# A change to a kernel

A Trainium2 kernel in raw Bass. Each change is traced through the code before it is run; then its result is given, and at the end why.

## The inputs

From the reference program:

~~~python
kernel_name = 'mk_decoder_preln_d1_seqx_r8_d90bc3'
~~~

The reference program's inputs, by name, type and shape:

~~~text
x: float32 [64, 64, 128]
ctx_1024: float32 [64, 64, 128]
L0_attn_W_DQ: float32 [128, 32]
L0_attn_b_DQ: float32 [32]
L0_attn_W_UQ: float32 [32, 1024]
L0_attn_b_UQ: float32 [1024]
L0_attn_W_DKV: float32 [128, 32]
L0_attn_b_DKV: float32 [32]
L0_attn_W_UK: float32 [32, 1024]
L0_attn_b_UK: float32 [1024]
L0_attn_W_UV: float32 [32, 1024]
L0_attn_b_UV: float32 [1024]
L0_attn_W_QR: float32 [32, 256]
L0_attn_b_QR: float32 [256]
L0_attn_W_KR: float32 [128, 32]
L0_attn_b_KR: float32 [32]
L0_attn_W_O: float32 [1024, 128]
L0_attn_b_O: float32 [128]
L0_xattn_Wg: float32 [128, 8]
L0_xattn_bg: float32 [8]
L0_xattn_W1: float32 [8, 128, 512]
L0_xattn_b1: float32 [8, 512]
L0_xattn_W2: float32 [8, 512, 128]
L0_xattn_b2: float32 [8, 128]
L0_ffn_gate_w: float32 [32, 128]
L0_ffn_gate_bias: float32 [32]
L0_ffn_w_gate: float32 [32, 64, 128]
L0_ffn_w_up: float32 [32, 64, 128]
L0_ffn_w_down: float32 [32, 128, 64]
L0_ffn_sh_gate: float32 [128, 128]
L0_ffn_sh_up: float32 [128, 128]
L0_ffn_sh_down: float32 [128, 128]
~~~

## The kernel

This version passes the check below. Parts that the changes do not touch are left out, as marked.

~~~python
import math
from contextlib import ExitStack
import concourse.bass as bass
from concourse import mybir
F32 = mybir.dt.float32
F32R = mybir.dt.float32r
U32 = mybir.dt.uint32
I32 = mybir.dt.int32
ALU = mybir.AluOpType
ACT = mybir.ActivationFunctionType
AX = mybir.AxisListType
ds = bass.ds
P = 128
T, D = 4096, 128
NT = T // P
ST = 512
NS = T // ST
TPS = ST // P
S = 64
SPT = P // S
H, DK, DC, DR = 8, 128, 32, 32
QR = DC + 1
KV = DC + DR
HP = H // 2
KR = S + QR
# ... lines 26 to 28 left out
NBK = (2 * T + E1 * (ST - 1)) // ST
NCB = NBK * FB
E2, I2 = 32, 64
NP2 = E2 // 2
NC2 = NP2 + 1
GR, GE, TOPG = 8, 4, 4
NG = NC2 // 4 * 3 + 1
NP = 6
FB2 = (0, 1, 4, 5)
# ... lines 38 to 52 stand in the diff
SM_SCALE = 1.0 / math.sqrt(DK + DR)
HUGE = 1e30
LAG1, NB1, RB1, WB, XB, BB = 4, 6, 4, 3, 3, 6
LAG2, RB2, CB2, TB2 = 3, 4, 10, 6
BEHIND, EARLY = 5, 5
SC = 4
BG = 2
NBG = NP2 // BG
SLOTS = dict(cmbA=-5, cmbB=-4, paggr=-3, prstd=-2, pnb=-1, pxn=0, pxT_ps=2, pxT=2, fxl=3, lg=4, lgS=4, back=5, sc=6, rt_a=7,
             rt_b=8, rt_c=9, rt_d=10, c_ps=14, cT=14, accS=8, tp=10, x2=12)
FIRST = dict(cmbB=4, paggr=4, pnb=5, pxn=7, pxT_ps=9, pxT=9, fxl=10, lg=12, lgS=12, back=13, sc=13, rt_a=13, rt_b=14, rt_c=15,
             rt_d=16, c_ps=18, cT=18)
def steps_at(i, p):
    steps = [(name, 1) for name, s in FIRST.items() if divmod(s, NC2) == (i, p)]
    return steps + [(name, j) for name, s in SLOTS.items() if name not in ("accS", "tp", "x2")
                    for j in [i + 1 if s >= 0 else i + 2] if s % NC2 == p and 2 <= j < NS]
def weighted_at():
    steps, done = {}, 0
    for n in range(NS * NC2):
        left = NS * NC2 - 1 - n
        last = max(1, done, n + 1 - min(BEHIND, left))
        steps[n], done = range(done, last), last
    assert done == NS * NC2
# ... lines 76 to 87 left out
def decoder_kernel(nc, x, ctx_in, W_DQ, b_DQ, W_UQ, b_UQ, W_DKV, b_DKV, W_UK, b_UK, W_UV, b_UV, W_QR, b_QR,
# ... lines 89 to 97 left out
    xs = nc.dram_tensor("x_sorted", (NBK * ST, D), F32, kind="Internal").ap()
# ... lines 99 to 101 left out
    with ExitStack() as stack:
# ... lines 103 to 105 left out
        bank = [stack.enter_context(nc.psum_tensor(f"bank{i}", [P, 512], F32)) for i in range(4)]
# ... lines 107 to 110 left out
        x_all = sb("x_all", [P, NT, D])
# ... lines 112 to 115 left out
        before = sb("before", [P, GR, GR])
# ... lines 117 to 128 left out
        with ExitStack() as outer:
# ... lines 130 to 133 left out
            obz, obb = (sb(n, [P, D]) for n in ("obz", "obb"))
# ... lines 135 to 137 left out
            bkv = sb("bkv", [2 * KV, 1])
# ... lines 139 to 162 left out
            wo_a = a("wo_a", [P, H, D])
# ... lines 164 to 177 left out
            xn = a("xn", [P, 2, TPS, D])
            xnh, xnl = (a(n, [P, ST], F32R) for n in ("xnh", "xnl"))
            cq = a("cq", [KR, 2, ST])
            kvS = a("kvS", [2 * KV, 2, ST], F32R)
            ckvD = a("ckvD", [DC, 2, TPS * SPT, 2, S])
            kst = a("kst", [KR, 2, HP, ST])
            smax, ssum, rden = (a(n, [P, NP, H, 1]) for n in ("smax", "ssum", "rden"))
            sm = a("sm", [P, NP, H * S])
            ph = a("ph", [P, H * S])
# ... lines 187 to 192 left out
        with ExitStack() as st:
# ... lines 194 to 196 left out
            xh, xl = (a(n, [P, 2, ST], F32R) for n in ("xh", "xl"))
# ... lines 198 to 233 left out
        s_rope, s_bias, s_wo = (sem(n) for n in ("rope_in", "head_biases_in", "wo_in"))
        s_xin = [sem(f"x_in{i}") for i in range(3)]
# ... lines 236 to 250 left out
        s_shift, s_exp1 = sem("router1_shifted"), sem("router1_exp")
        s_picked, s_rank, s_pos, s_eb = (
            sem(n) for n in ("router1_picked", "router1_ranks", "router1_positions", "block_experts"))
        s_rows, s_rowsS = sem("rows_spread"), sem("rows_read")
        s_hps, s_hqk, s_hv = (sem(n) for n in ("heads_transposed", "hq_and_hk", "hv"))
        s_gps, s_G, s_ops, s_N = (sem(n) for n in ("absorbed", "absorbed_read", "out_products", "out_products_read"))
# ... lines 257 to 263 stand in the diff
        F = {n: sem("f2_" + n) for n in (
            "up gate act rc t dn accS tp x2 cmb1 cmb bst pstat prstd pnb pxn pxT_ps fxh xT fxl lg lgS back sc cw c_ps cT "
            "chain").split()}
        s_cs = sem("c_rows_out")
        s_bc = [sem(f"c_broadcast{g}") for g in range(4)]
        s_out = sem("out_done")
# ... lines 270 to 286 left out
        def _(sp):
            def load_x(part):
                t = (slice(0, 8), slice(8, 16), slice(16, NT))[part]
                sp.dma_start(x_all[:, t, :], x_v[:, t, :]).then_inc(s_xin[part], 16)
            def load_ctx(i):
                sp.dma_start(ctxb[:, i, :, :], ctx_v[:, i * TPS:(i + 1) * TPS, :]).then_inc(s_ctx[i // 2], 16)
            for dst, w in ((wq_a, W_UQ), (wk_a, W_UK), (wv_a, W_UV)):
                sp.dma_start(dst[0:DC, :, :], w.rearrange("c (h k) -> c h k", h=H)).then_inc(s_heads, 16)
            load_x(0)
            sp.dma_start(wqr_a[0:DC, :, :], W_QR.rearrange("c (h r) -> c h r", h=H)).then_inc(s_rope, 16)
            sp.dma_start(wqr_a[DC:QR, :, :], b_QR.rearrange("(o h r) -> o h r", o=1, h=H)).then_inc(s_rope, 16)
# ... lines 298 to 311 stand in the diff
                         wraw[:, WB - 1, 0, :].unsqueeze(1).to_broadcast([P, NBK, F1])).then_inc(s_zero, 16)
            sp.wait_ge(s_eb, 1)
            def load_raw(g):
                if g == NG - 1:
                    for n, sh in enumerate((sh_gate, sh_up, sh_down)):
                        sp.dma_start(f2_raw(g)[:, n, :], sh).then_inc(s_late, 16)
# ... lines 318 to 323 left out
                sp.dma_start(dst, src).then_inc(s_late, 16)
            def load_expert(b):
                if b == WB - 1:
                    sp.wait_ge(s_zero, 16)
                if b >= WB:
                    sp.wait_ge(B["w1l"], b - WB + 1)
                    sp.wait_ge(B["w2l"], b - WB + 1)
                if b >= BB:
                    sp.wait_ge(B["yT"], b - BB + 1)
                e = sp.value_load(ebi[0:1, b:b + 1], min_val=0, max_val=E1 - 1)
                sp.dma_start(wraw[:, b % WB, 0, :].unsqueeze(1),
# ... lines 335 to 337 left out
                sp.dma_start(bcur[:, b % BB, :].unsqueeze(1), bT[:, ds(e, 1), :]).then_inc(s_w[b % WB], 16)
            def load_sorted(b):
                if b >= XB:
                    sp.wait_ge(B["xT_ps"], b - XB + 1)
                sp.dma_start(xg[:, b % XB, :, :], xs_v[b]).then_inc(s_xg[b % XB], 16)
            def store_sorted(b):
                sp.wait_ge(B["ysb"], b + 1)
                sp.dma_start(ys_v[b], ysb[:, b % 2, :, :]).then_inc(s_y[b % 2], 16)
            for b in range(WB):
                load_expert(b)
            for i in range(SC):
                sp.wait_ge(s_sc[i], NT // SC * 32)
# ... lines 350 to 362 left out
            def store_out(i):
                sp.wait_ge(F["x2"], i + 1)
                sp.dma_start(out_v[:, i * TPS:(i + 1) * TPS, :], x_all[:, i * TPS:(i + 1) * TPS, :]).then_inc(s_out, 16)
            def spread_c(j):
                sp.wait_ge(F["cT"], j + 1)
                for t in range(TPS):
                    sp.dma_start(cs[j][:, t * P:(t + 1) * P], cT[t * E2:(t + 1) * E2, :]).then_inc(s_cs, 16)
                sp.wait_ge(s_cs, 16 * TPS * (j + 1))
                rows = cs[j].rearrange("(k q) t -> q k t", q=2)
                for g in range(NBG):
                    at = slice(g * BG, (g + 1) * BG)
                    if j >= 1:
                        sp.wait_ge(F["t"], (j - 1) * NC2 + g * BG + 12)
                    before_it = j * NBG // 4 + g // 4
                    if before_it >= 1:
                        sp.wait_ge(s_bc[g % 4], 32 * before_it)
                    for q in range(2):
                        sp.dma_start(bcb[q * I2:(q + 1) * I2, at, :],
                                     rows[q:q + 1, at, :].to_broadcast([I2, BG, ST])).then_inc(s_bc[g % 4], 16)
# ... lines 382 to 388 left out
            sp.wait_ge(s_out, 16 * NS)
        @block.gpsimd
        def _(pool):
# ... lines 392 to 409 left out
            def rstd1(part):
                pool.wait_ge(s_stat, part + 1)
                t = slice(*PARTS[part])
                pool.tensor_tensor(mv1[:, t, 1], mv1[:, t, 1], mhalf[:, t], ALU.pow).then_inc(s_pow, 1)
# ... lines 414 to 437 left out
            def normalise_p(n):
                pool.wait_ge(A["rden"], n + 1)
                at = sm[:, n % NP, :].rearrange("p (h t) -> p h t", h=H)
                pool.tensor_tensor(at, at, rden[:, n % NP, :, :].to_broadcast([P, H, S]), ALU.mult)\
                    .then_inc(A["p"], 1)
            def rstd_pair(m):
                pool.wait_ge(A["eps"], m // 2 + 1)
                at = mva[:, (m - 1) % 8:(m - 1) % 8 + 2, 1]
                pool.tensor_tensor(at, at, mhalf[:, 0:2], ALU.pow).then_inc(A["rstd"], 1)
            def scatter(m):
                pool.wait_ge(A["xs"], m + 1)
# ... lines 449 to 451 left out
                for c in range(2):
                    pool.indirect_dma_start(out=xs, out_offset=bass.IndirectOffsetOnAxis(ap=posi[:, m, c:c + 1], axis=0),
                                            in_=xsb[:, m % SC, :], in_offset=None).then_inc(s_sc[m % SC], 16)
            def router1_positions():
                pool.wait_ge(s_cnt, 1)
                pool.wait_ge(s_base, 1)
                ch.done(pool.tensor_tensor(pa[:, :, :], pa[:, :, :], nbase[:, :].unsqueeze(2).to_broadcast([P, E1, NT]),
                                           ALU.add))
                for c, chosen in enumerate((pick, pick2)):
                    ch.done(pool.tensor_tensor(chosen[:, :, :], pa[:, :, :].rearrange("p e t -> p t e"),
                                               chosen[:, :, :], ALU.mult))
                    ch.done(pool.tensor_tensor(fold[:, :, :], chosen[:, :, 0:4], chosen[:, :, 4:8], ALU.add))
# ... lines 464 to 481 stand in the diff
            def w_high(b, part):
                if part == 0:
                    pool.wait_ge(s_w[b % WB], 48 * (b // WB + 1))
                if part == 0 and b >= 2:
                    pool.wait_ge(B["up"], FB * (b - 1))
                if part == 1 and b >= 2:
                    pool.wait_ge(B["dn"], FB * (b - 1))
                pool.tensor_scalar((W1h, W2h)[part][:, b % 2, :], wraw[:, b % WB, part, :], 1.0, 0.0, ALU.mult,
                                   ALU.add).then_inc(B[("w1h", "w2h")[part]], 1)
# ... lines 491 to 518 left out
            def rstd(j):
                pool.wait_ge(F["pstat"], j + 1)
                pool.tensor_tensor(mvp[:, :, 1], mvp[:, :, 1], meps[:, :], ALU.add).then_inc(F["prstd"], 1)
# ... lines 522 to 538 left out
        def _(act):
            def copy(dst, src):
                return act.activation(dst, src, ACT.Copy)
            for dst, b in ((wq_a, b_UQ), (wk_a, b_UK), (wv_a, b_UV)):
                act.dma_start(dst[DC:QR, :, :], b.rearrange("(o h k) -> o h k", o=1, h=H)).then_inc(s_heads, 16)
# ... lines 544 to 573 left out
            def out_absorbed():
                act.wait_ge(s_ops, 1)
                copy(Nov[:, :, :], bank[5][:, 0:2 * D].rearrange("p (k d) -> p k d", k=2))
                copy(obz[:, :], bank[5][:, 2 * D:3 * D]).then_inc(s_N, 1)
            def out_bias():
                act.wait_ge(s_ops, 2)
                copy(obb[:, :], bank[0][:, 3 * D:4 * D]).then_inc(s_N, 1)
            def normalise1(m, t):
                if m >= 2 and t == 0:
                    act.wait_ge(A["xT"], m - 1)
                at = m * TPS + t
                for part, (first, _) in enumerate(PARTS):
                    if at == first:
                        act.wait_ge(s_rstd1, part + 1)
                ins = act.activation(xn[:, m % 2, t, :], x_all[:, at, :], ACT.Identity, bias=nm1[:, at:at + 1],
                                     scale=mv1[:, at, 1:2])
                if t == TPS - 1:
                    ins.then_inc(A["xn"], 1)
            def head(name, m, part):
                q = m % 2
                if name == "xn":
                    normalise1(m, part)
                if name == "xh":
                    act.wait_ge(A["xT"], m + 1)
                    if m >= 1:
                        act.wait_ge(A["cq_ps"], m)
                    copy(xnh[:, :], bank[1][:, :]).then_inc(A["xh"], 1)
                if name == "kvS":
# ... lines 602 to 608 stand in the diff
                if name == "cqS":
                    act.wait_ge(A["cq_ps"], m + 1)
                    if m >= 2:
                        act.wait_ge(A["s_ps"], (m - 1) * TPS)
                    act.activation(cq[:, q, :], bank[3][0:KR, :], ACT.Identity, bias=bq[:, :]).then_inc(A["cq"], 1)
                if name == "kst":
                    act.wait_ge(A["k_ps"], m * HP + part + 1)
                    if m >= 2 and part == 0:
                        act.wait_ge(A["s_ps"], (m - 1) * TPS)
                    act.activation(kst[:, q, part, :], bank[2 + part % 2][0:KR, :], ACT.Identity,
                                   bias=kb[0:KR, part:part + 1]).then_inc(A["kst"], 1)
                if name == "vh":
                    act.wait_ge(A["v_ps"], m + 1)
                    if m == 0:
                        act.wait_ge(s_vzero, 1)
                    if m >= 2:
                        act.wait_ge(A["u_ps"], (m - 1) * TPS)
                    vp = bank[1][:, 0:TPS * SPT * DC].rearrange("p (b c) -> p b c", c=DC)
                    for j in range(2):
                        at = slice(j * S, (j + 1) * S)
                        ins = copy(vf[at, q, :, j, :], vp[at, :, :])
                    ins.then_inc(A["vh"], 1)
            def exponent(n):
                act.wait_ge(A["sm"], n + 1)
                at = sm[:, n % NP, :]
                act.activation(at, at, ACT.Exp, scale=SM_SCALE).then_inc(A["exp"], 1)
            def transposed_p(n):
                act.wait_ge(A["pT_ps"], n + 1)
                if n >= 1:
                    act.wait_ge(A["u_ps"], n)
                copy(ph[:, :], bank[6][:, :]).then_inc(A["ph"], 1)
# ... lines 640 to 647 left out
                for step in head_steps(n, ("vh", "kst", "kvS", "cqS", "xh", "xn")):
# ... lines 649 to 666 left out
            def sorted_high(b):
# ... lines 668 to 670 left out
                copy(xh[:, b % 2, :], bank[6][:, :]).then_inc(B["xh"], 1)
# ... lines 672 to 708 left out
            def prep_x(j):
                act.wait_ge(F["pxT_ps"], j + 1)
                copy(fxh[:, (j % 2) * ST:(j % 2 + 1) * ST], bank[7][:, :]).then_inc(F["fxh"], 1)
                copy(xTt[:, :], bank[7][:, :]).then_inc(F["xT"], 1)
# ... lines 713 to 767 left out
        def _(dve):
            tt, ts = dve.tensor_tensor, dve.tensor_scalar
# ... lines 770 to 775 left out
            def statistics(first, last):
                for t in range(first, last):
                    ins = dve.bn_stats(st6[:, t, :], x_all[:, t, :])
                ch.done(ins)
                for t in range(first, last):
                    ins = dve.bn_aggr(mv1[:, t, :], st6[:, t, :])
                ch.done(ins)
            def variance_eps(part):
                t = slice(*PARTS[part])
                ts(mv1[:, t, 1], mv1[:, t, 1], EPS, None, ALU.add).then_inc(s_stat, 1)
            def negated_mean1(part):
                dve.wait_ge(s_pow, part + 1)
                t = slice(*PARTS[part])
                dve.scalar_tensor_tensor(nm1[:, t], mv1[:, t, 0], -1.0, mv1[:, t, 1], ALU.mult, ALU.mult)\
                    .then_inc(s_rstd1, 1)
            dve.wait_ge(s_hps, 2)
            heads_k = bank[4][:, 0:H * QR].rearrange("p (h c) -> p h c", h=H)
            dve.tensor_copy(hk[:, :, :], heads_k[:, :, 0:DC])
            dve.tensor_copy(hkb[:, :, :], heads_k[:, :, DC:QR]).then_inc(s_hqk, 1)
            dve.wait_ge(s_xin[0], 16)
            statistics(0, 4)
            variance_eps(0)
            statistics(4, 8)
            negated_mean1(0)
            variance_eps(1)
            negated_mean1(1)
            dve.wait_ge(s_xin[1], 16)
            statistics(8, 16)
            variance_eps(2)
            def keys_low():
                dve.wait_ge(s_G, 1)
                tt(GB[0:KV, :, :, :].rearrange("p k j c -> p j k c"),
                   bank[3][0:KV, :].rearrange("p (j k c) -> p j k c", j=2, k=HP),
                   GA[0:KV, :, :, :].rearrange("p k j c -> p j k c").bitcast(F32), ALU.subtract).then_inc(s_gb, 1)
            def out_bias():
                dve.wait_ge(s_small, N_SMALL)
# ... lines 812 to 826 stand in the diff
                    dve.wait_ge(s_lg1, q - 1)
                dve.tensor_copy(cxT[:, q % 2, :, :], pair_banks[:, :, :]).then_inc(s_cxT, 1)
            rev_b = rev[:, :].unsqueeze(1).to_broadcast([P, NT, E1])
            def reach_top(dst, values, top):
                ch.done(dve.tensor_reduce(top[:, :, :], values, AX.X, ALU.max))
                ch.done(tt(dst[:, :, :], values, top[:, :, :].to_broadcast([P, NT, E1]), ALU.is_equal))
            def first_key(dst, k):
                ch.done(tt(dst[:, :, :], dst[:, :, :], rev_b, ALU.mult))
                ch.done(dve.tensor_reduce(k[:, :, :], dst[:, :, :], AX.X, ALU.max))
            def only_first(dst, k):
                ch.done(tt(dst[:, :, :], dst[:, :, :], k[:, :, :].to_broadcast([P, NT, E1]), ALU.is_equal))
            counts = bank[0][:, NT * E1:2 * NT * E1]
            within = bank[0][:, 0:NT * E1]
            def router1_pick():
                dve.wait_ge(s_rowsS, 1)
                dve.wait_ge(s_consts, N_CONSTS)
                for half in range(2):
                    dve.wait_ge(s_back, half + 1)
                    t = slice(half * NT // 2, (half + 1) * NT // 2)
                    tt(lgt[:, t, :], pair_banks[:, half, :].rearrange("p (t c) -> p t c", c=DC)[:, :, 0:E1],
                       bgb[:, :].unsqueeze(1).to_broadcast([P, NT // 2, E1]), ALU.add).then_inc(s_lgt, 1)
# ... lines 848 to 854 left out
            def router1_picked():
                first_key(pick2, key)
                only_first(pick2, key)
                tt(lgt[:, :, :], pick[:, :, :], pick2[:, :, :], ALU.add).then_inc(s_picked, 1)
                tt(second[:, :, :], second[:, :, :], best[:, :, :], ALU.subtract).then_inc(s_shift, 1)
            def router1_counts():
                dve.wait_ge(s_rank, 1)
                ch.done(dve.tensor_tensor_scan(cum[:, 1:1 + E1 * NT], counts,
                                               lgt[:, :, :].rearrange("p t e -> p (t e)"), 0.0, ALU.add, ALU.bypass))
                tt(pa[:, :, :].rearrange("p e t -> p (e t)"), within, cum[:, 0:E1 * NT], ALU.add).then_inc(s_cnt, 1)
            def router1_bases():
# ... lines 866 to 870 left out
                ch.done(dve.tensor_reduce(nblk[:, :], cmp8[:, :, :], AX.X, ALU.add))
                ch.done(tt(cmp8[:, :, :], nblk[:, :].unsqueeze(1).to_broadcast([P, E1, E1]), before[:, :, :], ALU.mult))
                ch.done(dve.tensor_reduce(nexc[:, :], cmp8[:, :, :], AX.X, ALU.add))
                dve.scalar_tensor_tensor(nbase[:, :], nexc[:, :], float(ST), starts, ALU.mult, ALU.subtract)\
                    .then_inc(s_base, 1)
            def router1_blocks():
                ch.done(tt(ninc[:, :], nexc[:, :], nblk[:, :], ALU.add))
                ch.done(tt(cmpb[:, :, :], ninc[:, :].unsqueeze(1).to_broadcast([P, NBK, E1]),
                           blk[:, :].unsqueeze(2).to_broadcast([P, NBK, E1]), ALU.is_le))
                ch.done(dve.tensor_reduce(ebf[:, :], cmpb[:, :, :], AX.X, ALU.add))
                ch.done(ts(ebf[:, :], ebf[:, :], float(E1 - 1), None, ALU.min))
                dve.tensor_copy(ebi[:, :], ebf[:, :]).then_inc(s_eb, 1)
            def router1_weights():
                dve.wait_ge(s_exp1, 1)
                ch.done(ts(key[:, :, :], second[:, :, :], 1.0, None, ALU.add))
                ch.done(dve.reciprocal(wts[:, :, 0:1], key[:, :, :]))
                ch.done(tt(wts[:, :, 1:2], wts[:, :, 0:1], second[:, :, :], ALU.mult))
            def router1(n):
                if n == 1:
                    out_bias()
                if n == 2:
                    router1_pick()
                if n == 3:
# ... lines 894 to 899 stand in the diff
                    router1_blocks()
# ... lines 901 to 908 stand in the diff
            def head(name, m, part):
                q = m % 2
                if name == "xl":
# ... lines 912 to 918 stand in the diff
            def residual1(n):
                dve.wait_ge(A["xo"], n // TPS + 1)
                dve.wait_ge(A["o_ps"], n + 1)
                xr = x_all[:, n, :]
                tt(xr, xr, bank[0][:, 0:D], ALU.add).then_inc(A["x1"], 1)
            def scaled(m):
                dve.wait_ge(A["rstd"], m // 2 + 1)
                if m >= SC:
                    dve.wait_ge(s_sc[m % SC], 32 * (m // SC))
                ts(xsb[:, m % SC, :], x_all[:, m, :], mva[:, m % 8, 0:1], mva[:, m % 8, 1:2],
                   ALU.subtract, ALU.mult).then_inc(A["xs"], 1)
            def summed(n):
                b = n % NP
                dve.wait_ge(A["exp"], n + 1)
                dve.tensor_reduce(ssum[:, b, :, :], sm[:, b, :].rearrange("p (h t) -> p h t", h=H), AX.X, ALU.add)\
                    .then_inc(A["sum"], 1)
            def maximum(n):
                b = n % NP
                banked = score_banks[:, :, 0:HP * S].rearrange("p j (k t) -> p j k t", k=HP)
                top = smax[:, b, :, :].rearrange("p (j k) o -> p j k o", j=2)
                dve.wait_ge(A["s_ps"], n + 1)
                dve.tensor_reduce(top, banked, AX.X, ALU.max).then_inc(A["max"], 1)
                dve.wait_ge(A["max"], n + 1)
                if n >= NP:
                    dve.wait_ge(A["pT_ps"], n - NP + 1)
                tt(sm[:, b, :].rearrange("p (j k t) -> p j k t", j=2, k=HP), banked, top.to_broadcast([P, 2, HP, S]),
                   ALU.subtract).then_inc(A["sm"], 1)
            for n in range(-LEAD, NT + TAIL):
                if n == -8:
# ... lines 948 to 976 stand in the diff
                    if o % 2 == 1:
                        dve.wait_ge(A["mva"], o + 1)
                        at = mva[:, (o - 1) % 8:(o - 1) % 8 + 2, 1]
# ... lines 980 to 992 stand in the diff
                tt(xl[:, b % 2, :], bank[6][:, :], xh[:, b % 2, :].bitcast(F32), ALU.subtract).then_inc(B["xl"], 1)
            def w1_low(b):
                dve.wait_ge(B["w1h"], b + 1)
                tt(W1l[:, b % 2, :], wraw[:, b % WB, 0, :], W1h[:, b % 2, :].bitcast(F32), ALU.subtract)\
                    .then_inc(B["w1l"], 1)
            w1_low(0)
            sorted_low(0)
            for n in range(NCB):
# ... lines 1001 to 1006 left out
                tt(h1l[:, n % NB1, :], r1[:, n % RB1, :], h1h[:, n % NB1, :].bitcast(F32), ALU.subtract)\
# ... lines 1008 to 1020 left out
            def combine(j, h):
                dve.wait_ge(s_yg[j % 2][h], 64 * (j // 2 + 1))
                for c in range(2):
                    if c == 1:
                        dve.wait_ge(F["cmb1"], 2 * j + h + 1)
                    for t in (2 * h, 2 * h + 1):
                        xr = x_all[:, j * TPS + t, :]
# ... lines 1028 to 1047 left out
            def low_x(j):
                dve.wait_ge(F["fxh"], j + 1)
                dve.wait_ge(F["xT"], j + 1)
                at = slice((j % 2) * ST, (j % 2 + 1) * ST)
                tt(fxl[:, at], bank[7][:, :], fxh[:, at].bitcast(F32), ALU.subtract).then_inc(F["fxl"], 1)
            def residual(j):
                dve.wait_ge(F["tp"], j + 1)
                xr = x_all[:, j * TPS:(j + 1) * TPS, :]
                tt(xr, xr, bank[7][:, :].rearrange("p (t d) -> p t d", t=TPS), ALU.add).then_inc(F["x2"], 1)
# ... lines 1057 to 1100 left out
            def gated(n):
# ... lines 1102 to 1105 left out
                tt(rc_s[:, n % CB2, :], r_s[:, n % RB2, :], bank[3 + n % 3][:, :], ALU.mult).then_inc(F["rc"], 1)
            def weighted(n):
# ... lines 1108 to 1117 left out
                tt(t_s[:, n % TB2, :], rc_s[:, n % CB2, :], bcb[:, p - 1, :], ALU.mult).then_inc(F["t"], 1)
# ... lines 1119 to 1132 left out
            for i in range(NS):
# ... lines 1134 to 1144 left out
            residual(NS - 1)
        @block.tensor
        def _(pe):
            mm = pe.matmul
            def transpose(dst, src):
                n = src.shape[0]
                return pe.transpose(dst, src, ident[0:n, 0:n])
            def unread(where, count):
# ... lines 1153 to 1165 stand in the diff
                    mm(bank[3][r * S:r * S + DC, h * S:(h + 1) * S], hk[:, h, :], hq[:, h, :], start=True, stop=True)
            pe.wait_ge(s_rope, 16 * 2)
            for h in range(H):
                for r in range(2):
                    mm(bank[3][r * S + DC:(r + 1) * S, h * S:(h + 1) * S], wqr_a[:, h, :], ident[0:QR, 0:S],
                       start=True, stop=True)
            for h in range(H):
# ... lines 1173 to 1179 stand in the diff
                for at, r in ((64, gbrow), (48, brow)):
                    mm(bank[0][:, at:at + r.shape[1]], ones_r[:, :], r[:, :], start=True, stop=True)
                transpose(bank[0][:, 0:NC1], b1f[:, :])
                transpose(bank[0][:, 192:192 + E1], b2r[:, :])
                transpose(bank[0][:, 128:128 + E2], gwf[:, :]).then_inc(s_rows, 1)
            def context(q):
# ... lines 1186 to 1192 left out
            def logits1(q):
# ... lines 1194 to 1199 left out
                for i in range(2):
                    at = i * P
# ... lines 1202 to 1211 left out
            def out_absorbed():
                pe.wait_ge(s_hv, 1)
                pe.wait_ge(s_wo, 16)
                pe.wait_ge(s_G, 2)
                for h in range(H):
                    at = slice(h % 4 * DC, (h % 4 + 1) * DC)
                    mm(bank[5][at, h // 4 * D:(h // 4 + 1) * D], hv[:, h, :], wo_a[:, h, :], start=True, stop=True)
                for h in range(H):
                    at = slice(h % 4 * DC, (h % 4 + 1) * DC)
                    ins = mm(bank[5][at, 2 * D:3 * D], hvb[:, h, :], wo_a[:, h, :], start=(h < 4), stop=(h >= 4))
                ins.then_inc(s_ops, 1)
            def out_bias():
                pe.wait_ge(s_consts, N_CONSTS)
                pe.wait_ge(s_orow, 1)
                pe.wait_ge(s_lgT, NQ)
                mm(bank[0][:, 3 * D:4 * D], onesM[:, :], obz[:, :], start=True, stop=True).then_inc(s_ops, 1)
# ... lines 1228 to 1233 stand in the diff
            def three(dst, wh, wl, xh, xl, start=True, stop=True):
                mm(dst, wh, xh, start=start, stop=False)
                mm(dst, wh, xl, start=False, stop=False)
                return mm(dst, wl, xh, start=False, stop=stop)
            def blocks(ap, b):
                return ap.rearrange("p (c b s) -> p c b s", b=SPT, s=S)[:, :, b, :]
            def head(name, m, part):
                q = m % 2
                if name == "xT":
                    pe.wait_ge(A["xn"], m + 1)
                    if m >= 2:
                        pe.wait_ge(A["vh"], m - 1)
                    for t in range(TPS):
                        ins = transpose(bank[1][:, t * P:(t + 1) * P], xn[:, q, t, :])
                    ins.then_inc(A["xT"], 1)
                if name == "kv":
                    pe.wait_ge(A["xl"], m + 1)
                    if m == 0:
                        pe.wait_ge(s_gsplit, 1)
                    if m >= 1:
                        pe.wait_ge(A["kst"], (m - 1) * HP + 3)
                    three(bank[2][:, :], wkvh[:, :], wkvl[:, :], xnh[:, :], xnl[:, :]).then_inc(A["kv_ps"], 1)
                if name == "cq":
                    if m >= 1:
                        pe.wait_ge(A["kst"], m * HP)
                    three(bank[3][0:KR, :], wdqh[:, :], wdql[:, :], xnh[:, :], xnl[:, :]).then_inc(A["cq_ps"], 1)
# ... lines 1260 to 1265 stand in the diff
                        pe.wait_ge(A["cq"], m + 1)
                    if part >= 2:
                        pe.wait_ge(A["kst"], m * HP + part - 1)
                    dst = bank[2 + part % 2][0:KR, :]
                    for g, start in ((GA, True), (GB, False)):
                        ins = mm(dst, g[:, part, :, :].rearrange("p j c -> p (j c)")[:, 0:KR], kvS[:, q, :],
                                 start=start, stop=not start)
                    ins.then_inc(A["k_ps"], 1)
                if name == "v":
                    pe.wait_ge(A["kvh"], m + 1)
                    pe.wait_ge(A["xl"], min(m + 2, NS))
                    for b in range(TPS * SPT):
                        ins = transpose(bank[1][:, b * DC:(b + 1) * DC],
# ... lines 1279 to 1287 stand in the diff
                    ins = mm(bank[0][:, 0:D], uS[:, c, :], Nov[:, c, :], start=(c == 0), stop=(c == 1))
                ins.then_inc(A["o_ps"], 1)
            def transposed_p(n):
                if n < NV:
                    pe.wait_ge(A["p"], n + 1)
                else:
                    pe.wait_ge(A["pv"], n - NV + 1)
                if n == 0:
                    pe.wait_ge(s_lgt, 1)
                if n >= 1:
                    pe.wait_ge(A["ph"], n)
                for c in range(H // 2):
                    ins = transpose(bank[6][:, c * P:(c + 1) * P], sm[:, n % NP, c * P:(c + 1) * P])
                ins.then_inc(A["pT_ps"], 1)
            def values(n):
                m, t = n // TPS, n % TPS
                if t == 0:
                    pe.wait_ge(A["vh"], m + 1)
                pe.wait_ge(A["ph"], n + 1)
                if n == 0:
                    pe.wait_ge(s_N, 2)
# ... lines 1309 to 1311 left out
                for b in range(SPT):
                    for c in range(2):
                        p_c = ph[:, :].rearrange("p (k c b s) -> p k c b s", c=2, b=SPT, s=S)[:, :, c, b, :]
                        ins = mm(blocks(bank[7][c * S:(c + 1) * S, 0:2 * P], b),
# ... lines 1316 to 1318 left out
            def score(n):
                m, t = n // TPS, n % TPS
                if t == 0:
                    pe.wait_ge(A["kst"], (m + 1) * HP)
                    pe.wait_ge(A["cq"], m + 1)
                if n == 0:
                    pe.wait_ge(s_G, 2)
                    pe.wait_ge(s_N, 1)
                if n >= 1:
                    pe.wait_ge(A["sm"], n)
                for b in range(SPT):
                    at = slice(t * P + b * S, t * P + (b + 1) * S)
                    for j in range(2):
                        rows = slice(j * S, j * S + QR)
                        ins = mm(score_banks[b * S:(b + 1) * S, j, 0:HP * S].rearrange("p (k t) -> p k t", k=HP),
# ... lines 1334 to 1340 stand in the diff
                for step in head_steps(n, ("xT", "kv", "cq", "keys", "v")):
# ... lines 1342 to 1347 stand in the diff
                    logits1(CTX["product"].index(n))
                if n in CTX["back"]:
                    logits_back(CTX["back"].index(n))
                if n in CTX["turn"]:
                    context(CTX["turn"].index(n))
                if n == -6:
# ... lines 1354 to 1359 stand in the diff
                    ranks()
            pe.wait_ge(A["x1"], NT)
            for m in range(NT - 6, NT):
                pe.wait_ge(s_sc[m % SC], 32 * (m // SC + 1))
                for c in range(9):
                    mm(bank[0][:, c % 3 * D:(c % 3 + 1) * D], tri[:, :], onesM[:, :], start=True, stop=True)
            def to_features(b):
                pe.wait_ge(s_xg[b % XB], 16 * (b // XB + 1))
                if b >= 1:
                    pe.wait_ge(B["xl"], b)
# ... lines 1370 to 1372 left out
            def expert_up(n):
                b, c = n // FB, n % FB
                if c == 0:
                    pe.wait_ge(B["xl"], b + 1)
# ... lines 1377 to 1379 left out
                at = slice(c * P, (c + 1) * P)
                three(gate_bank1(n)[:, :], W1h[:, b % 2, at], W1l[:, b % 2, at], xh[:, b % 2, :], xl[:, b % 2, :])\
                    .then_inc(B["up"], 1)
            def expert_down(n):
# ... lines 1384 to 1389 left out
                at = slice(c * P, (c + 1) * P)
# ... lines 1391 to 1420 left out
            def up_product(i, p):
                n, w = i * NC2 + p, weights_of(p)
                at = slice((i % 2) * ST, (i % 2 + 1) * ST)
# ... lines 1424 to 1453 left out
            def prep_logits(j):
                pe.wait_ge(F["xT"], j + 1)
# ... lines 1456 to 1518 left out
~~~

## The check

Each version is built for the chip and then run in the instruction-level simulator with its race detector on. The run must end, and the outputs must be finite and agree with the reference within bounds. A version can fail by a data race, a semaphore race, a deadlock, NaN or inf, wrong values, a read of memory that it has not written, or a refusal by the build. The simulator fills memory that was never written with NaN and refuses most reads of bytes that still belong to an earlier tile.

## Change 1, to the kernel above

~~~diff
--- before.py
+++ after.py
@@ -38,15 +38,16 @@
 SCALE2 = 2.5
 EPS = 1e-5
 HEAD = dict(xn=((-12, 0), (-11, 1), (-9, 2), (-9, 3)), xT=((-7, 0),), xh=((-6, 0),), xl=((-6, 0),), kv=((-5, 0),),
-            cq=((-5, 0),), kvS=((-4, 0),), cqS=((-3, 0),), kvlo=((-3, 0),),
+            cq=((-5, 0),), kvS=((-4, 0),), cqS=((-3, 0),), kvlo=((-4, 0),),
             keys=((-3, 0), (-3, 1), (-2, 2), (-2, 3)), kst=((-2, 0), (-2, 1), (-1, 2), (-1, 3)), v=((0, 0),), vh=((1, 0),))
-LAG = dict(exp=1, sum=2, norm=3, pT=4, u=5, out=6, rstd=7, xs=9, scatter=9)
+LAG = dict(exp=1, sum=1, norm=2, pT=3, u=4, out=5, rstd=6, xs=8, scatter=8)
 LEAD = 12
 TAIL = 10
+PB = 4
 NV = NT - 3
 NQ = 4
 CTX = dict(turn=(-6, -4, -3, -2), copy=(-4, -3, -2, -1), product=(-3, -2, -1, 0), read=(-2, -1, 0, 1), back=(1, 2))
-PARTS = ((0, 4), (4, 8), (8, 16), (16, 24), (24, 32))
+PARTS = ((0, 4), (4, 8), (8, 16), (16, 32))
 def head_steps(n, names):
     return [(name, (n - offset) // TPS, part) for name in names for offset, part in HEAD[name]
             if (n - offset) % TPS == 0 and 0 <= (n - offset) // TPS < NS]
@@ -257,7 +258,7 @@
         s_gsplit, s_gb, s_orow, s_cnt = sem("attn_weights_split"), sem("keys_low"), sem("orow"), sem("counts_read")
         s_f2ps, s_f2h, s_f2l = sem("f2_transposed"), sem("f2_high"), sem("f2_low")
         A = {n: sem("at_" + n) for n in (
-            "xn xo xT xh xl kv_ps kvh kv cq_ps cq k_ps kst v_ps vh s_ps max sm exp sum rden p pv pT_ps ph "
+            "xn xo xT xh xl kv_ps kvs kvh kv cq_ps cq k_ps kst v_ps vh s_ps max sm exp sum rden p pv pT_ps ph "
             "u_ps uh o_ps x1 bst mva eps rstd xs").split()}
         B = {n: sem("f1_" + n) for n in (
             "xT_ps xh xl up r hh hl dn yT yt_ps ysb w1h w1l w2h w2l").split()}
@@ -298,14 +299,14 @@
             load_x(1)
             for i in range(0, 4):
                 load_ctx(i)
-            sp.dma_start(wo_a[:, :, :], W_O.rearrange("(h k) d -> k h d", h=H)).then_inc(s_wo, 16)
             for dst, src in ((wg_a[:, 0:E1], Wg), (brow[:, :], row(bg)), (gbrow[:, :], row(gate_bias)),
                              (b1f[:, :], b1.rearrange("e (b p) -> (e b) p", p=P)), (gwf[:, :], gate_w),
                              (b2r[:, :], b2), (bo_row[:, :], row(b_O))):
                 sp.dma_start(dst, src).then_inc(s_small, 16)
+            load_x(2)
+            sp.dma_start(wo_a[:, :, :], W_O.rearrange("(h k) d -> k h d", h=H)).then_inc(s_wo, 16)
             for i in range(4, NS):
                 load_ctx(i)
-            load_x(2)
             sp.wait_ge(s_ctx[NQ - 1], 32)
             sp.wait_ge(s_zsrc, 1)
             sp.dma_start(xs_v.rearrange("b p t d -> p b (t d)"),
@@ -464,18 +465,24 @@
                     ch.done(pool.tensor_tensor(fold[:, :, 0:2], fold[:, :, 0:2], fold[:, :, 2:4], ALU.add))
                     ch.done(pool.tensor_tensor(posf[:, :, c:c + 1], fold[:, :, 0:1], fold[:, :, 1:2], ALU.add))
                 pool.tensor_copy(posi[:, :, :], posf[:, :, :]).then_inc(s_pos, 1)
+            def add_out_bias(m):
+                pool.wait_ge(A["xn"], m + 1)
+                xr = x_all[:, m * TPS:(m + 1) * TPS, :]
+                pool.tensor_tensor(xr, xr, obb[:, :].unsqueeze(1).to_broadcast([P, TPS, D]), ALU.add).then_inc(A["xo"], 1)
+            rstd1(3)
             for n in range(NT + TAIL):
                 m = n - LAG["norm"]
                 if 0 <= m < NV:
                     normalise_p(m)
-                if n == 1:
-                    rstd1(3)
-                if n == 7:
-                    rstd1(4)
-                    router1_positions()
+                if n == 4:
+                    pool.wait_ge(s_N, 2)
+                if 4 <= n < 4 + PB:
+                    add_out_bias(n - 4)
                 m = n - LAG["rstd"]
                 if 0 <= m < NT and m % 2 == 1:
                     rstd_pair(m)
+                if n == 7:
+                    router1_positions()
                 m = n - LAG["scatter"]
                 if 0 <= m < NT:
                     scatter(m)
@@ -602,7 +609,7 @@
                     act.wait_ge(A["kv_ps"], m + 1)
                     if m == 0:
                         act.wait_ge(s_bias, N_BIAS)
-                    act.activation(kvS[:, q, :], bank[2][:, :], ACT.Identity, bias=bkv[:, :])
+                    act.activation(kvS[:, q, :], bank[2][:, :], ACT.Identity, bias=bkv[:, :]).then_inc(A["kvs"], 1)
                     act.activation(ckvD[:, q, :, :, :], bank[2][0:DC, :].rearrange("p (b s) -> p b s", s=S).unsqueeze(2)
                                    .to_broadcast([DC, TPS * SPT, 2, S]), ACT.Identity, bias=bkv[0:DC, :])\
                         .then_inc(A["kvh"], 1)
@@ -812,15 +819,14 @@
                 dve.wait_ge(s_N, 1)
                 tt(obz[0:1, :], obz[0:1, :], bo_row[:, :], ALU.add).then_inc(s_orow, 1)
             def statistics_rest(n):
+                if n == -4:
+                    dve.wait_ge(s_xin[2], 16)
+                if -4 <= n <= -1:
+                    statistics(32 + 4 * n, 36 + 4 * n)
                 if n == -1:
-                    dve.wait_ge(s_xin[2], 16)
-                if n in (-1, 0, 5, 6):
-                    first = {-1: 16, 0: 20, 5: 24, 6: 28}[n]
-                    statistics(first, first + 4)
-                if n in (0, 6):
-                    variance_eps(3 if n == 0 else 4)
-                if n in (3, 8):
-                    negated_mean1(3 if n == 3 else 4)
+                    variance_eps(3)
+                if n == 2:
+                    negated_mean1(3)
             def context(q):
                 dve.wait_ge(s_ctp, q + 1)
                 if q >= 2:
@@ -894,6 +900,8 @@
                     router1_pick2()
                 if n == 4:
                     router1_picked()
+                if n == 5:
+                    router1_counts()
                 if n == 6:
                     router1_bases()
                 if n == 10:
@@ -901,8 +909,6 @@
                 if n == NT + 2:
                     router1_weights()
             def add_out_bias(m):
-                if m == 0:
-                    dve.wait_ge(s_N, 2)
                 dve.wait_ge(A["xn"], m + 1)
                 xr = x_all[:, m * TPS:(m + 1) * TPS, :]
                 tt(xr, xr, obb[:, :].unsqueeze(1).to_broadcast([P, TPS, D]), ALU.add).then_inc(A["xo"], 1)
@@ -912,7 +918,7 @@
                     dve.wait_ge(A["xh"], m + 1)
                     tt(xnl[:, :], bank[1][:, :], xnh[:, :].bitcast(F32), ALU.subtract).then_inc(A["xl"], 1)
                 if name == "kvlo":
-                    dve.wait_ge(A["kvh"], m + 1)
+                    dve.wait_ge(A["kvs"], m + 1)
                     at = kvS[KV:2 * KV, q, :]
                     dve.scalar_tensor_tensor(at, bank[2][KV:2 * KV, :], bkv[KV:2 * KV, :], at.bitcast(F32),
                                              ALU.add, ALU.subtract).then_inc(A["kv"], 1)
@@ -948,29 +954,13 @@
                     keys_low()
                     negated_mean1(2)
                 o, u, m = n - LAG["out"], n - LAG["sum"], n - LAG["xs"]
-                if n == 6:
-                    router1_counts()
                 if 0 <= o < NT:
                     residual1(o)
-                if n == 0:
-                    head("kvlo", 1, 0)
-                for name, j, part in head_steps(n, ("kvlo",)):
-                    if j != 1:
-                        head(name, j, part)
-                if 0 <= u < NT:
-                    summed(u)
                 if 0 <= m < NT:
                     scaled(m)
                 if 0 <= o < NT:
                     dve.wait_ge(A["x1"], o + 1)
                     dve.bn_stats(st6a[:, o % 2, :], x_all[:, o, :]).then_inc(A["bst"], 1)
-                if 0 <= u < NT:
-                    dve.wait_ge(A["sum"], u + 1)
-                    dve.reciprocal(rden[:, u % NP, :, :], ssum[:, u % NP, :, :]).then_inc(A["rden"], 1)
-                    if u >= NV:
-                        dve.wait_ge(A["rden"], u + 1)
-                        at = sm[:, u % NP, :].rearrange("p (h t) -> p h t", h=H)
-                        tt(at, at, rden[:, u % NP, :, :].to_broadcast([P, H, S]), ALU.mult).then_inc(A["pv"], 1)
                 if 0 <= o < NT:
                     dve.wait_ge(A["bst"], o + 1)
                     dve.bn_aggr(mva[:, o % 8, :], st6a[:, o % 2, :]).then_inc(A["mva"], 1)
@@ -980,13 +970,22 @@
                         ts(at, at, EPS, None, ALU.add).then_inc(A["eps"], 1)
                 if 0 <= n < NT:
                     maximum(n)
-                for step in head_steps(n, ("xl",)):
+                for step in head_steps(n, ("xl", "kvlo")):
                     head(*step)
+                if 0 <= u < NT:
+                    summed(u)
+                if 0 <= u < NT:
+                    dve.wait_ge(A["sum"], u + 1)
+                    dve.reciprocal(rden[:, u % NP, :, :], ssum[:, u % NP, :, :]).then_inc(A["rden"], 1)
+                    if u >= NV:
+                        dve.wait_ge(A["rden"], u + 1)
+                        at = sm[:, u % NP, :].rearrange("p (h t) -> p h t", h=H)
+                        tt(at, at, rden[:, u % NP, :, :].to_broadcast([P, H, S]), ALU.mult).then_inc(A["pv"], 1)
                 if n in CTX["copy"]:
                     context(CTX["copy"].index(n))
                 statistics_rest(n)
                 router1(n)
-                if n % TPS == 0 and 4 <= n < NT + 4:
+                if n % TPS == 0 and PB <= (n - 4) // TPS < NS:
                     add_out_bias((n - 4) // TPS)
             def sorted_low(b):
                 dve.wait_ge(B["xh"], b + 1)
@@ -1153,13 +1152,13 @@
                 for _ in range(count):
                     mm(where[:, 0:P], ident[:, :], ident[:, :], start=True, stop=True)
             pe.wait_ge(s_ident, 1)
-            unread(bank[6], 14)
+            unread(bank[6], 5)
             pe.wait_ge(s_heads, 16 * 6)
             for n, w in enumerate((wq_a, wk_a, wv_a)):
                 for h in range(H):
                     ins = transpose(bank[3 + n][:, h * QR:(h + 1) * QR], w[:, h, :])
                 ins.then_inc(s_hps, 1)
-            unread(bank[6], 4)
+            unread(bank[6], 2)
             pe.wait_ge(s_hqk, 2)
             for h in range(H):
                 for r in range(2):
@@ -1173,7 +1172,7 @@
                 j, k = h // HP, h % HP
                 ins = mm(bank[4][j * S:(j + 1) * S, k:k + 1], hq[:, h, :], hkb[:, h, :], start=True, stop=True)
             ins.then_inc(s_gps, 1)
-            unread(bank[6], 8)
+            unread(bank[6], 3)
             def spread_rows():
                 pe.wait_ge(s_consts, 3)
                 pe.wait_ge(s_small, N_SMALL)
@@ -1228,6 +1227,7 @@
             def ranks():
                 pe.wait_ge(s_picked, 1)
                 pe.wait_ge(s_N, 2)
+                pe.wait_ge(A["x1"], 1)
                 chosen = lgt[:, :, :].rearrange("p t e -> p e t")
                 mm(bank[0][:, 0:NT * E1], tri[:, :], chosen, start=True, stop=True)
                 mm(bank[0][:, NT * E1:2 * NT * E1], onesM[:, :], chosen, start=True, stop=True).then_inc(s_rank, 1)
@@ -1260,6 +1260,7 @@
                 if name == "keys":
                     if part == 0:
                         pe.wait_ge(A["kv"], m + 1)
+                        pe.wait_ge(A["kvh"], m + 1)
                         if m == 0:
                             pe.wait_ge(s_gb, 1)
                     if part == 1:
@@ -1279,9 +1280,9 @@
                                         ckvD[:, q, b, :, :].rearrange("p j s -> p (j s)"))
                     ins.then_inc(A["v_ps"], 1)
             def output(n):
-                if n == 0:
+                if n == 1:
                     pe.wait_ge(s_cnt, 1)
-                else:
+                if n >= 1:
                     pe.wait_ge(A["x1"], n)
                 pe.wait_ge(A["uh"], n + 1)
                 for c in range(2):
@@ -1334,7 +1335,7 @@
                                  cq[rows, m % 2, at], kst[rows, m % 2, :, at], start=True, stop=True)
                 ins.then_inc(A["s_ps"], 1)
             for n in range(-LEAD, NT + TAIL):
-                if 0 <= n - LAG["out"] < NT:
+                if 0 <= n - LAG["out"] < NT and n != 6:
                     output(n - LAG["out"])
                 if 0 <= n - LAG["pT"] < NT:
                     transposed_p(n - LAG["pT"])
@@ -1342,6 +1343,8 @@
                     head(*step)
                 if 0 <= n - LAG["u"] < NT:
                     values(n - LAG["u"])
+                if n == 6:
+                    output(n - LAG["out"])
                 if 0 <= n < NT:
                     score(n)
                 if n in CTX["product"]:
@@ -1354,6 +1357,8 @@
                     spread_rows()
                 if n == -3:
                     out_absorbed()
+                if n == 2:
+                    unread(bank[0], 4)
                 if n == 3:
                     out_bias()
                 if n == 5:
~~~

### Trace

1. Hunks in order.
- Constants: `kvlo` moves from -3 to -4. Every LAG from `sum` on drops by 1. `PB = 4`. PARTS has four entries, the last (16, 32).
- Semaphore `A["kvs"]` is added.
- SP: `load_x(2)` goes ahead of `wo_a` and ctx 4..7.
- Pool: `add_out_bias` for m 0..3 at n 4..7, `rstd1(3)` before the loop, positions after `rstd_pair`.
- ACT: the kvS write increments `kvs`.
- DVE: statistics at n -4..-1, counts at n=5, the s_N wait leaves, `kvlo` waits on `kvs`, `summed` goes after `maximum`, bias only for m 4..7.
- PE: fewer `unread`, `ranks` waits x1, `keys` waits kvh, `output(0)` has no s_cnt wait, `output(1)` moves after `values(2)`, `unread(bank[0], 4)` at n=2.

2. Semaphore names. A has 34 names, B 14 and F 28, plus a few dozen singles. One more stays under the 256 on the core, of which some are reserved.

3. SP order. Neither moved load contains a wait, and each keeps its own semaphore. Readers wait on `s_xin[2]` 16 and `s_wo` 16. Closed.

4. PARTS. DVE waits `s_xin[2]` at n=-4. `statistics(32+4n, 36+4n)` gives 16..20 at -4 and 28..32 at -1, so all 16 tiles are covered. `variance_eps(3)` then makes s_stat 4. Pool `rstd1(3)` waits 4 and gives s_pow 4. DVE `negated_mean1(3)` at n=2 waits 4. ACT first uses tile 16 for m=4, t=0, at n=16-12=4, waiting s_rstd1 4. Does Pool's early block starve DVE? Pool is held until DVE n=-1; the printed DVE work before that (xl, kvlo, statistics, context) waits on ACT, PE and DMA, and on Pool only for rstd parts 0..2. `normalise_p(0)` is at Pool n=2 anyway. No cycle.

5. kvlo at n=4m-4. DVE waits `kvs`, raised by the activation that wrote all 128 partitions of `kvS[:, q, :]`, then rewrites partitions 64..127. Meanwhile ACT may still read `bank[2][0:DC]` for ckvD. Is that a bank conflict? DVE reads partitions 64..127 (quadrants 2, 3) and ACT reads 0..31 (quadrant 0). The Trainium skill's PSUM page states that a collision needs the same bank and the same 32-partition quadrant, and that different quadrants of one bank ran clean. bkv reaches DVE through ACT's s_bias wait.
 `keys` part 0 overwrites bank[2]; it now waits both `kv` and `kvh`, so both readers are finished. `v` waits kvh for ckvD. The next `kv(m+1)` waits `kst`, which follows keys. For m=0: PE kv at -5, ACT kvS and DVE kvlo at -4, keys at -3. For m=1: DVE n=0, where `maximum(0)` needs only `score(0)`, ahead of any keys of m=1. For m=7: n=24, same shape.

6. Shared semaphore `xo`. Pool raises it to 1..4 and DVE to 5..8. Can a DVE increment satisfy a wait meant for Pool? DVE's first own add is m=4 at n=20, after `residual1(15)` in that iteration and `residual1(12)` at n=17, which waited xo >= 4. Thus all Pool increments precede it. `residual1(16)` at n=21 waits 5. The last add, m=7, is at n=32, and residual1(28) at 33 waits 8. Fully ordered.

7. Pool's x_all writes. Each waits `A["xn"] >= m+1`, so ACT has read the four tiles; ACT's wait on s_rstd1 carries the DVE statistics, and those carry the load. obb is covered by s_N 2 at Pool n=4. Operands are all SBUF, legal for Pool. The removed DVE wait on s_N guarded only obb; by DVE's m=4, xo >= 4 from Pool carries it.

8. Bank 0 in PE. At n=2 `unread` writes columns 0..127. Who still reads bank 0? `out_bias` at n=3 names s_lgT NQ as its guard, one iteration later. At n=2, however, `logits_back(1)` stands before the unread and turns the second half of the logits, which needs quarters 2 and 3 already read. Its wait lines are left out, as are those for the spread rows. No printed line shows a missing order.
 At n=3 `out_bias` writes columns 384..511, read by ACT, s_N 2. At n=4 `values(0)` waits s_N 2, so PE is past that reader before `output(0)` at n=5. The lost s_cnt wait on output(0) matters only if ranks came first; ranks is at the end of n=5 and now waits `A["x1"] >= 1`, so DVE has read output(0)'s sum. Ranks fill columns 0..511; `output(1)` at n=6 waits s_cnt 1. Then output(n) waits x1 >= n.

9. Cycle check around n=5. Pool n=4: normalise_p(2) needs rden 3 (DVE n=3), then s_N 2, then xo=1. PE n=5: output(0), transposed_p(2), values(1), score(5), ranks. DVE n=5: residual1(0) takes xo 1 and o_ps 1 and gives x1=1; maximum(5) takes s_ps 6; counts takes s_rank. PE n=6: transposed_p(3), values(2), output(1) with s_cnt, score(6). DVE residual1(1) waits o_ps 2. It advances.

10. ACT around s_N. `values(0)` is now at PE n=4, not 5, and needs ACT's `out_bias` copy. ACT `transposed_p(1)` waits u_ps 1 and would sit at ACT n=4 if it follows LAG["pT"]. If ACT's out_bias call came after it at n=4, a cycle would exist. The call site is left out; at n=3, or ahead of that step, there is none. This remains open.

11. Steady state, n=15. DVE maximum(15) waits pT_ps 10, tile 9, done by PE at n=12. Then summed(14) waits exp 15; ACT exponent(14) needs sm 15 from DVE n=14. Pool normalise_p(13) waits rden 14, from DVE n=14. PE transposed_p(12) waits p 13, Pool n=14. rden slot 14%6=2 held tile 8, whose pT_ps 9 `maximum(14)` awaited, so the slot is free. reciprocal waits `sum`; the in-place multiply for u >= 29 waits `rden`.

12. Late lags. rstd_pair(1) at Pool n=7 waits eps 1, raised at DVE n=6 (o=1). Positions at n=7 wait s_cnt (DVE 5) and s_base (DVE 6). scaled(0) at n=8 waits rstd 1; scatter(0) at Pool n=8 waits xs 1, after positions on the same queue. mva has 8 slots for a spread of 3. Last scatter: 31+8=39, inside NT+TAIL-1=41. scaled(m>=4) waits s_sc.

13. Weighing. No fault follows from printed lines. The riskiest new access is kvlo's read of bank[2] beside ACT's ckvD read, closed by disjoint quadrants and by `pe.wait_ge(A["kvh"], m + 1)`. The leftover risk is the unseen place of ACT's out_bias, which would give a deadlock. The version is expected to pass.

Verdict before the run: it passes the check (chance of passing: 77 in 100).

### Result

The version passed the check. It also gave the right result on a Trainium2 chip.

## Why change 1 passed

A near version failed with a data race:

~~~text
PsumBankConflict: PSUM bank conflict (core 0): PE WRITE(bank2) and the earlier Activation READ(bank2) both use PSUM bank 2, partitions 0-31, and nothing orders them: the earlier instruction is Activation instruction #24 and engine PE is only synchronized with Activation instructions through #23.
Prior Instruction I-2150 : ACT Activation out=[dt.float32@ckvD_set:[[2048, 32], [1, 1024]]] in=[dt.float32@bank2_set:[[512, 32], [64, 8], [0, 2], [1, 64]], dt.float32@bkv_set:[[1, 32], [1, 1]], 1, 0] func=ActivationFunctionType.Identity  update:S[at_kvh]++1
[cut]
~~~

From that version to this one:

~~~diff
--- before.py
+++ after.py
@@ -470,4 +470,5 @@
                 xr = x_all[:, m * TPS:(m + 1) * TPS, :]
                 pool.tensor_tensor(xr, xr, obb[:, :].unsqueeze(1).to_broadcast([P, TPS, D]), ALU.add).then_inc(A["xo"], 1)
+            rstd1(3)
             for n in range(NT + TAIL):
                 m = n - LAG["norm"]
@@ -1260,4 +1261,5 @@
                     if part == 0:
                         pe.wait_ge(A["kv"], m + 1)
+                        pe.wait_ge(A["kvh"], m + 1)
                         if m == 0:
                             pe.wait_ge(s_gb, 1)
~~~

The easiest break is bank 2 after `kvlo` stopped waiting for `kvh`. ACT reads bank 2 twice: the `kvS` activation, now ending in `A["kvs"]`, then the `ckvD` activation, ending in `A["kvh"]`. DVE's `kvlo` now needs only `kvs`, so `A["kv"]` no longer implies that the `ckvD` read has finished. PE's `keys` part 0 then writes `bank[2][0:KR, :]`, which includes partitions 0-31. The added `pe.wait_ge(A["kvh"], m + 1)` orders that write.

The near version lacks this line. It also lacks `rstd1(3)` before the Pool loop, which has no part in this message. The message names PE WRITE(bank2) against the ACT read that updates `at_kvh` (I-2150, Activation #24), with PE synchronized only through #23. That fits the chain `kvs`, `kvlo`, `kv`, `keys`; that #23 is the `kvS` activation is likely. In the kernel before the change, `kvlo` waited for `A["kvh"]`, so `kv` carried the order.

DVE reading partitions 64-127 while ACT reads 0-31 is allowed by the PSUM page of the Trainium skill: a collision needs one bank and one 32-partition quadrant. The rule deciding the near failure, that nothing orders two engines on bank 2, partitions 0-31, comes from the message and agrees with that page. The near version's behaviour on a chip: not run.

The trace in hindsight. The forecast was right. Step 5 decided it: "it now waits both `kv` and `kvh`" is the line whose absence produced the near version's message, and the quadrant argument covers DVE beside ACT.

Step 2 is false at "B 14": the printed string holds 15 names; A 34 and F 28 recount correctly.

Step 8 rested on left-out wait lines for the logits and spread rows, and step 10 on the left-out call site of ACT's `out_bias`. The pass settles that the feared cycle in step 10 does not occur and that the checker finds no missing order on bank 0. The chip run gave the right result.

To carry over. When a consumer is moved to an earlier semaphore of a producer that reads a PSUM bank twice, check every later writer of that bank that relied on the consumer's own semaphore to cover the second read.
